# A change to a kernel

A Trainium2 kernel in raw Bass. Each change is traced through the code before it is run; then its result is given, and at the end why.

## The inputs

The reference program's inputs, by name, type and shape:

~~~text
dense_ctx: float32 [2048, 16]
ids: int32 [2048, 39]
tbl_0: float32 [1250, 16]
tbl_1: float32 [1250, 16]
tbl_2: float32 [125000, 16]
tbl_3: float32 [125000, 16]
tbl_4: float32 [12500, 16]
tbl_5: float32 [125000, 16]
tbl_6: float32 [125000, 16]
tbl_7: float32 [125000, 16]
tbl_8: float32 [1250, 16]
tbl_9: float32 [12500, 16]
tbl_10: float32 [12500, 16]
tbl_11: float32 [12500, 16]
tbl_12: float32 [12500, 16]
tbl_13: float32 [12500, 16]
tbl_14: float32 [1000, 16]
tbl_15: float32 [1000, 16]
tbl_16: float32 [125000, 16]
tbl_17: float32 [12500, 16]
tbl_18: float32 [1000, 16]
tbl_19: float32 [1000, 16]
tbl_20: float32 [1250, 16]
tbl_21: float32 [12500, 16]
tbl_22: float32 [1250, 16]
tbl_23: float32 [12500, 16]
tbl_24: float32 [12500, 16]
tbl_25: float32 [1250, 16]
tbl_26: float32 [125000, 16]
tbl_27: float32 [125000, 16]
tbl_28: float32 [1250, 16]
tbl_29: float32 [1250, 16]
tbl_30: float32 [12500, 16]
tbl_31: float32 [12500, 16]
tbl_32: float32 [12500, 16]
tbl_33: float32 [125000, 16]
tbl_34: float32 [125000, 16]
tbl_35: float32 [1250, 16]
tbl_36: float32 [125000, 16]
tbl_37: float32 [1250, 16]
tbl_38: float32 [1250, 16]
W_top1: float32 [272, 512]
b_top1: float32 [512]
W_top2: float32 [512, 256]
b_top2: float32 [256]
W_top3: float32 [256, 1]
L0_rec_w0: float32 [39, 39, 128]
L0_rec_w1: float32 [39, 64, 128]
L0_rec_w2: float32 [39, 64, 128]
L0_rec_b0: float32 [128]
L0_rec_b1: float32 [128]
L0_rec_b2: float32 [128]
~~~

## The kernel

This version passes the check below.

~~~python
import concourse.bass as bass
from concourse import mybir
from contextlib import ExitStack
F32 = mybir.dt.float32
F32R = mybir.dt.float32r
I32 = mybir.dt.int32
ALU = mybir.AluOpType
ACT = mybir.ActivationFunctionType
BATCH, NF, D, S, K1 = 2048, 39, 16, 128, 64
DENSE, H1, H2 = 16, 512, 256
GAP = 32
DX = 3 * GAP
TB = 128
TILES = BATCH // TB
DC = 4
CPT = D // DC
N = DC * TB
R2 = 2 * NF
NO = 3
R0 = NO * NF
T0 = 7
LAST0 = 2 * NF
T1 = 20
PAIRS = T1 // 2
PRE = 4
L1B, L2, STEPS = PAIRS - PRE, PAIRS, 2 * PAIRS
SPLIT = {0, 2, 5, 6, 7, 8, 10, 13, 14, 15, 17, 18}
RING = 4
XSLOTS = PAIRS + PRE
TRANSPOSE_AT, X2_AT = 0, 1
ROWS_AT, ROWS_COPY_AT = 2, 3
SUM_AT = [3, 5, 7, 9, 11, 12, 14]
SQUARE_LAG, CONTRACT_LAG = 2, 3
RELU2_AT, RELU1_AT, RELU0_AT = 3, 9, 19
SPL = sorted(SPLIT)
PLAIN = [k for k in range(STEPS) if k not in SPLIT]
NS, NS_PRE = len(SPL), sum(L1B <= k < L2 for k in SPL)
CREDIT = 2
FOLD_CREDIT = 9
Z_CREDIT = 1
AUX = 2 + T0
SCRATCH = 4
SINGLE = 2 * PRE + 1
SINGLE_STEPS = [k for k in range(STEPS) if (k + PRE if k < L1B else k - L1B if k < L2 else k - L2) == SINGLE // 2]
assert all(k in SPLIT for k in SINGLE_STEPS)
PER = dict(step=STEPS * CPT, split=NS * CPT, group=3 * CPT, aux=AUX * CPT)
def step_no(c, k, end=False):
    return PRE + STEPS * c + k - (PRE if end and k >= L2 else 0)
def splits_to(c, k, end=False):
    return NS_PRE + NS * c + sum(s <= k for s in SPL) - (NS_PRE if end and k >= L2 else 0)
def group_no(c, layer, skipped=0):
    return 3 * c + {2: 0, 1: 1, 0: 2}[layer] - skipped
def x_slot(chunk, p):
    return PRE * (chunk % 2) + p if p < PRE else PRE + p
def field(t, j):
    return NF - 1 if t == SINGLE else 2 * t + j - (2 if t > SINGLE else 0)
def fills(T, c, p):
    return 2 * T + c // 2 + 1 if p < PRE else CPT * T + c + 1
def build(nc, ids, tables, x0_dram, sel0_d, inc_d, w0a_d, w0b_d, w1_d, w2_d, b_d, dense_d, wt1_d, wx_d, bt1_d, wt2_d, bt2_d,
          wt3_d, out):
    ctx = ExitStack()
    with ctx:
        def sb(name, shape, dt=F32):
            return ctx.enter_context(nc.sbuf_tensor(name, shape, dt))
        def pb(name, shape):
            return ctx.enter_context(nc.psum_tensor(name, shape, F32))
        def sem(name):
            return ctx.enter_context(nc.semaphore(name))
        ids_sb = sb("ids_sb", [TB, TILES, NF], I32)
        idx = sb("idx", [TB, NF], I32)
        emb = sb("emb", [TB, NF, D])
        emb2 = sb("emb2", [TB, D, 2, NF])
        x2 = sb("x2", [R2, 2, N], F32R)
        sel0 = sb("sel0", [R2, T0 + 1, R0], F32R)
        rows_sb = sb("rows_sb", [NF, 2, N])
        sq = sb("sq", [R0, 2, N])
        xb = sb("xb", [128, XSLOTS, 2, N])
        xk1 = sb("xk1", [128, 2, N])
        xk2 = sb("xk2", [128, N])
        P = sb("P", [128, RING, 2, N])
        Ph = sb("Ph", [128, RING, 2, N], F32R)
        Pl = sb("Pl", [128, RING, 2, N], F32R)
        w0 = sb("w0", [R0, T0, S])
        wp = sb("wp", [128, len(PLAIN), 2, S])
        wh = sb("wh", [128, NS, 2, S], F32R)
        wl = sb("wl", [128, NS, 2, S], F32R)
        bias = sb("bias", [S, 3])
        direct = sb("direct", [128, 3, DC, TB])
        half = sb("half", [128, 2, TB])
        feat = sb("feat", [128, 2, BATCH])
        ident = sb("ident", [128, 128])
        dense = sb("dense", [DX, BATCH], F32R)
        wt3 = sb("wt3", [128, H2 // 128])
        bt1 = sb("bt1", [128, H1 // 128])
        bt2 = sb("bt2", [128, H2 // 128])
        xflat = xb[:, :, :, :].rearrange("p q j n -> p (q j n)")
        at = [0]
        def stage(rows, a, b):
            at[0] += a * b
            return xflat[0:rows, at[0] - a * b:at[0]].rearrange("p (a b) -> p a b", b=b)
        sel0_st, inc = stage(R2, T0 + 1, R0), stage(R0, T0, NF)
        w0a_st, w0b_st = stage(R0, T0, S), stage(R0, T0, S)
        w_st = stage(128, NS, 2 * S).rearrange("p q (j m) -> p q j m", j=2)
        xt = xb[:, :, :, :].rearrange("p q j n -> p (q j) n")
        wt1 = xt[:, 0:2, :]
        wt2 = xt[:, 2:4, :].rearrange("p a (b n) -> p (a b) n", n=H2)
        wx_st = xt[0:DX, 4, :]
        dense_st = xt[0:DX, 8:12, :].rearrange("p t n -> p (t n)")
        y_sb = xt[0:1, 12:16, :].rearrange("p t n -> p (t n)")
        h1 = xt[:, 16:24, :].rearrange("p (u m) n -> p u m n", u=2)
        h2 = xt[:, 24:28, :].rearrange("p (u m) n -> p u m n", u=2)
        assert SPL[5] < L2
        wt1h, wt1l = (v[:, 0:4].rearrange("p q j m -> p (q j m)").rearrange("p (t n) -> p t n", n=H1)
                      for v in (wh, wl))
        wx = wh[0:DX, 4:6].rearrange("p q j m -> p (q j m)")
        ps = pb("ps", [128, 8, N])
        z_ps = ps[:, 0:2, :]
        z0_ps = ps[:, 2, :]
        aux_ps = ps[:, 3:5, :]
        m1_ps, m2_ps, m3_ps = ps[:, 4:8, :], ps[:, 0:2, :], ps[:, 3, :]
        ids_in = sem("ids_in")
        weights_in = sem("weights_in")
        parts_made = sem("parts_made")
        weights_made = sem("weights_made")
        incident = sem("incident")
        idx_ready = sem("idx_ready")
        gathered = sem("gathered")
        high_done = sem("high_done")
        emb2_ready = sem("emb2_ready")
        settled = sem("settled")
        aux_ready = sem("aux_ready")
        aux_read = sem("aux_read")
        rows_written = sem("rows_written")
        rows_settled = sem("rows_settled")
        xb_in = [sem(f"xb_in_{q}") for q in range(XSLOTS)]
        products = sem("products")
        rounded = sem("rounded")
        low_ready = sem("low_ready")
        steps_done = sem("steps_done")
        squares_done = sem("squares_done")
        xk1_ready = sem("xk1_ready")
        xk2_ready = sem("xk2_ready")
        z_read = sem("z_read")
        folds = sem("folds")
        dense_in = sem("dense_in")
        mlp_in = sem("mlp_in")
        mlp_high = sem("mlp_high")
        mlp_low = sem("mlp_low")
        dense_high = sem("dense_high")
        dense_low = sem("dense_low")
        feat_high = sem("feat_high")
        feat_low = sem("feat_low")
        m1_ready = sem("m1_ready")
        m1_read = sem("m1_read")
        m2_ready = sem("m2_ready")
        m2_read = sem("m2_read")
        m3_ready = sem("m3_ready")
        m3_read = sem("m3_read")
        out_done = sem("out_done")
        block = ctx.enter_context(nc.Block())
        def dram_pair(k):
            if k >= L2:
                return w2_d[:, 2 * (k - L2):2 * (k - L2) + 2, :]
            p = (k + PRE) % PAIRS
            return w1_d[:, 2 * p:2 * p + 2, :]
        n_loads = 8 + STEPS
        all_steps = TILES * PER["step"]
        groups = TILES * PER["group"]
        blocks = BATCH // N
        def folds_for(s):
            tiles = (s + 1) * N // TB
            return FOLD_CREDIT + 3 * min(tiles * PER["group"] + 2, groups)
        def ring_left(s):
            return all_steps - RING + 1 + s
        def feat_block(s):
            return feat[:, :, s * N:(s + 1) * N]
        @block.sync
        def _(sp):
            sp.dma_start(ids_sb[:, :, :], ids.rearrange("(t p) f -> p t f", p=TB)).then_inc(ids_in, 16)
            for dst, src in ((w0a_st, w0a_d), (w0b_st, w0b_d), (inc, inc_d), (sel0_st, sel0_d),
                             (bias[:, :], b_d), (wt3[:, :], wt3_d), (bt1[:, :], bt1_d), (bt2[:, :], bt2_d)):
                sp.dma_start(dst, src).then_inc(weights_in, 16)
            for q, k in enumerate(SPL):
                sp.dma_start(w_st[:, q], dram_pair(k)).then_inc(weights_in, 16)
            for q, k in enumerate(PLAIN):
                sp.dma_start(wp[:, q], dram_pair(k)).then_inc(weights_in, 16)
            def write_rows(T, c):
                sp.wait_ge(aux_read, T * PER["aux"] + AUX * c + 2)
                sp.dma_start(x0_dram[c % SCRATCH, 0:NF, :], rows_sb[:, c % 2, :]).then_inc(rows_written, 16)
                sp.wait_ge(rows_written, 16 * (T * CPT + c + 1))
                sp.sem_inc(rows_settled, 1)
            def spread(c, p):
                q = x_slot(c, p)
                for j in range(2):
                    h, h2 = field(2 * p, j), field(2 * p + 1, j)
                    src = x0_dram[c % SCRATCH, h:h2 + 1:h2 - h, :]
                    sp.dma_start(xb[j * K1:(j + 1) * K1, q, :, :], src.unsqueeze(0).broadcast_to([K1, 2, N]))\
                        .then_inc(xb_in[q], 16)
            sp.wait_ge(weights_made, 6)
            sp.wait_ge(parts_made, 2)
            for c in range(2):
                write_rows(0, c)
                for p in range(PRE if c else PAIRS):
                    spread(c, p)
            def tile(T, last=False):
                for c in range(CPT):
                    if not (last and c >= 2):
                        write_rows(T, c + 2)
                    if last and c == CPT - 1:
                        continue
                    for p in range(PAIRS):
                        if last and c == 2 and p < PRE:
                            continue
                        sp.wait_ge(products, T * PER["step"] + step_no(c, L2 + p) + 1 + CREDIT)
                        spread(c + 2 if p < PRE else c + 1, p)
            with sp.Fori(0, TILES - 1) as T:
                tile(T)
            tile(TILES - 1, last=True)
            sp.wait_ge(products, CREDIT + PRE + all_steps - STEPS)
            sp.dma_start(wt1, wt1_d[0:256, :].rearrange("(t p) n -> p t n", p=128)).then_inc(mlp_in, 16)
            sp.dma_start(wt2, wt2_d.rearrange("(t p) n -> p t n", p=128)).then_inc(mlp_in, 16)
            sp.dma_start(wx_st, wx_d).then_inc(mlp_in, 16)
            sp.wait_ge(products, CREDIT + all_steps - (PAIRS - PRE))
            sp.dma_start(dense_st, dense_d).then_inc(dense_in, 16)
            sp.wait_ge(m3_read, BATCH // N)
            sp.dma_start(out.rearrange("(a n) o -> a (n o)", a=1), y_sb).then_inc(out_done, 16)
            sp.wait_ge(out_done, 16)
        @block.gpsimd
        def _(pool):
            for layer in range(3):
                pool.memset(direct[:, layer], 0.0).then_inc(folds, 3)
            pool.memset(ident[:, :], 0.0).then_inc(idx_ready, 1)
            pool.wait_ge(idx_ready, 1)
            pool.affine_select(out=ident[:, :], in_=ident[:, :], compare_op=ALU.not_equal, fill=1.0, base=0,
                               pattern=[[-1, 128]], channel_multiplier=1).then_inc(idx_ready, 1)
            pool.wait_ge(ids_in, 16)
            def settle():
                pool.sem_inc(settled, 1)
            def pick_ids(T):
                settle()
                pool.tensor_copy(idx[:, :], ids_sb[:, bass.ds(T, 1), :].rearrange("p a f -> p (a f)"))\
                    .then_inc(idx_ready, 1)
                pool.wait_ge(idx_ready, T + 3)
                settle()
            def gather(f):
                pool.indirect_dma_start(emb[:, f, :], None, tables[f],
                                        bass.IndirectOffsetOnAxis(ap=idx[:, f:f + 1], axis=0)).then_inc(gathered, 16)
            def split_emb(T):
                pool.wait_ge(gathered, (T + 1) * (16 * NF))
                settle()
                src = emb[:, :, :].rearrange("p f d -> p d f")
                pool.tensor_copy(emb2[:, :, 0, :].bitcast(F32R), src).then_inc(high_done, 1)
                pool.wait_ge(high_done, T + 1)
                pool.tensor_tensor(emb2[:, :, 1, :].bitcast(F32R), src, emb2[:, :, 0, :], ALU.subtract)\
                    .then_inc(emb2_ready, 1)
            def fold(n, layer, T, q):
                rows, col = {0: (slice(0, K1), 0), 1: (slice(K1, S), 0), 2: (slice(0, S), 1)}[layer]
                pool.wait_ge(z_read, Z_CREDIT + n + 1)
                r = direct[rows, layer]
                h = half[rows]
                f = feat[rows, col, bass.ds(T * TB, TB)]
                pool.tensor_tensor(h, r[:, 0:2], r[:, 2:4], ALU.add).then_inc(folds, 1)
                pool.wait_ge(folds, FOLD_CREDIT + 3 * n + 1)
                settle()
                if q == 0:
                    pool.tensor_tensor(f, h[:, 0], h[:, 1], ALU.add).then_inc(folds, 2)
                else:
                    pool.tensor_tensor(f, f, h[:, 0], ALU.add).then_inc(folds, 1)
                    pool.wait_ge(folds, FOLD_CREDIT + 3 * n + 2)
                    settle()
                    pool.tensor_tensor(f, f, h[:, 1], ALU.add).then_inc(folds, 1)
                pool.wait_ge(folds, FOLD_CREDIT + 3 * n + 3)
                settle()
            pick_ids(0)
            for f in range(NF):
                gather(f)
            split_emb(0)
            for g in range(2):
                fold(g, 0, 0, g)
            def tile(T, first=False, last=False):
                if not last:
                    pool.wait_ge(emb2_ready, T + 1)
                    pick_ids(T + 1)
                G = T * PER["group"] + 1
                for c in range(CPT):
                    skipped = int(last and c == CPT - 1)
                    if not (first and c == 0):
                        fold(G + group_no(c, 2, skipped), 2, T - (c == 0), (c - 1) % CPT)
                    if not last and c < 2:
                        for f in range(20 * c, min(20 * c + 20, NF)):
                            gather(f)
                        pool.wait_ge(gathered, 16 * (NF * (T + 1) + min(20 * c + 20, NF)))
                    fold(G + group_no(c, 1, skipped), 1, T, c)
                    if not last and c == 1:
                        pool.wait_ge(aux_ready, T * PER["aux"] + AUX * (c + 2) + 1)
                        split_emb(T + 1)
                    if not (last and c >= 2):
                        fold(G + group_no(c, 0), 0, T + (c + 2) // CPT, (c + 2) % CPT)
            tile(0, first=True)
            with pool.Fori(1, TILES - 1) as T:
                tile(T)
            tile(TILES - 1, last=True)
            fold(TILES * PER["group"] - 1, 2, TILES - 1, CPT - 1)
        @block.scalar
        def _(act):
            act.wait_ge(weights_in, 16 * n_loads)
            act.activation(sel0[:, :, :], sel0_st, ACT.Copy).then_inc(parts_made, 1)
            act.activation(wh[:, :, :, :], w_st, ACT.Copy).then_inc(parts_made, 1)
            act.activation(half[0:1, 0, 0:1], bias[0:1, 0:1], ACT.Copy).then_inc(z_read, Z_CREDIT)
            def copy_x2(T, number, slot):
                act.wait_ge(aux_ready, T * PER["aux"] + number + 1)
                act.activation(x2[:, slot, :], aux_ps[0:R2, number % 2, :], ACT.Copy).then_inc(aux_read, 1)
            def copy_rows(T, number, slot):
                act.wait_ge(aux_ready, T * PER["aux"] + number + 1)
                act.activation(rows_sb[:, slot, :], aux_ps[0:NF, number % 2, :], ACT.Copy).then_inc(aux_read, 1)
            def square(T, number, t):
                rows = LAST0 if t == T0 - 1 else R0
                act.wait_ge(aux_ready, T * PER["aux"] + number + 1)
                act.activation(sq[0:rows, t % 2, :], aux_ps[0:rows, number % 2, :], ACT.Square).then_inc(aux_read, 1)
            def round_(T, s):
                act.wait_ge(products, T * PER["step"] + s + 1 + CREDIT)
                act.activation(Ph[:, s % RING], P[:, s % RING], ACT.Copy).then_inc(rounded, 1)
            def relu(layer, chunk, n, before, z):
                lo, hi = slice(0, K1), slice(K1, S)
                b = bias[:, layer:layer + 1]
                if layer < 2:
                    xk, ready = ((xk1[:, chunk % 2], xk1_ready), (xk2, xk2_ready))[layer]
                    act.activation(xk[lo, :], z[lo], ACT.Relu, bias=b[lo])
                    act.activation(xk[hi, :], z[lo], ACT.Relu, bias=b[lo]).then_inc(ready, 1)
                rows_in = slice(0, S) if layer == 2 else hi
                rows_out = (lo, hi, slice(0, S))[layer]
                act.wait_ge(folds, FOLD_CREDIT + (3 * before + 1 if before is not None else 0))
                act.activation(direct[rows_out, layer].rearrange("p d b -> p (d b)"), z[rows_in], ACT.Relu,
                               bias=b[rows_in]).then_inc(z_read, 1)
            for g in range(2):
                copy_x2(0, AUX * g, g)
                copy_rows(0, AUX * g + 1, g)
                for t in range(T0):
                    square(0, AUX * g + 2 + t, t)
                    s = t - (T0 - PRE - 1)
                    if g and 0 <= s < PRE and L1B + s in SPLIT:
                        round_(0, s)
                act.wait_ge(squares_done, g + 1)
                relu(0, g, g, g - 1 if g else None, z0_ps)
            def tile(T, first=False, last=False):
                G = T * PER["group"] + 1
                for c in range(CPT):
                    end = last and c == CPT - 1
                    no0 = last and c >= 2
                    skipped = int(end)
                    for k in range(STEPS):
                        aux = AUX * (c + 2)
                        if k == X2_AT and not no0:
                            copy_x2(T, aux, c % 2)
                        if k == ROWS_COPY_AT and not no0:
                            act.wait_ge(rows_written, 16 * (T * CPT + c + 1))
                            copy_rows(T, aux + 1, c % 2)
                        if k - SQUARE_LAG in SUM_AT and not no0:
                            t = SUM_AT.index(k - SQUARE_LAG)
                            square(T, aux + 2 + t, t)
                        if k == RELU2_AT and not (first and c == 0):
                            act.wait_ge(steps_done, T * PER["step"] + step_no(c - 1, STEPS - 1) + 1)
                            n = G + group_no(c, 2, skipped)
                            relu(2, c - 1, n, None if first and c == 1 else n - 3 + skipped, z_ps[:, (c - 1) % 2])
                        if k == RELU1_AT:
                            act.wait_ge(steps_done, T * PER["step"] + step_no(c, L1B - 1) + 1)
                            n = G + group_no(c, 1, skipped)
                            relu(1, c, n, None if first and c == 0 else n - 3 + skipped, z_ps[:, c % 2])
                        if k in SPLIT and not (end and L1B <= k < L2):
                            round_(T, step_no(c, k, end))
                        if end and k == L2 + 3:
                            act.wait_ge(mlp_in, 3 * 16)
                            act.wait_ge(steps_done, all_steps - PAIRS)
                            act.activation(wt1h, wt1, ACT.Copy).then_inc(mlp_high, 1)
                            act.activation(wx, wx_st, ACT.Copy).then_inc(mlp_high, 1)
                        if end and k == STEPS - 1:
                            act.wait_ge(dense_in, 16)
                            act.activation(dense[:, :], dense_st, ACT.Copy).then_inc(dense_high, 1)
                        if k == RELU0_AT and not no0:
                            act.wait_ge(squares_done, T * CPT + c + 3)
                            n = G + group_no(c, 0)
                            relu(0, c + 2, n, n - (2 if first and c == 0 else 3), z0_ps)
            tile(0, first=True)
            with act.Fori(1, TILES - 1) as T:
                tile(T)
            tile(TILES - 1, last=True)
            def round_feat(s):
                act.wait_ge(folds, folds_for(s))
                act.wait_ge(steps_done, ring_left(s))
                act.activation(Ph[:, s], feat_block(s), ACT.Copy).then_inc(feat_high, 1)
            for s in range(blocks - 1):
                round_feat(s)
            act.wait_ge(steps_done, all_steps)
            relu(2, CPT - 1, groups - 1, groups - 3, z_ps[:, (CPT - 1) % 2])
            for s in range(blocks + 2):
                if s < blocks:
                    for m in range(H1 // 128):
                        act.wait_ge(m1_ready, 4 * s + m + 1)
                        if s >= 2:
                            act.wait_ge(m2_ready, 2 * (s - 1))
                        act.activation(h1[:, s % 2, m, :], m1_ps[:, m, :], ACT.Relu,
                                       bias=bt1[:, m:m + 1]).then_inc(m1_read, 1)
                if s == 1:
                    round_feat(blocks - 1)
                if 1 <= s <= blocks:
                    for m in range(H2 // 128):
                        act.wait_ge(m2_ready, 2 * (s - 1) + m + 1)
                        if s >= 3:
                            act.wait_ge(m3_ready, s - 2)
                        act.activation(h2[:, (s - 1) % 2, m, :], m2_ps[:, m, :], ACT.Relu,
                                       bias=bt2[:, m:m + 1]).then_inc(m2_read, 1)
                if s >= 2:
                    act.wait_ge(m3_ready, s - 1)
                    act.activation(y_sb[:, (s - 2) * N:(s - 1) * N], m3_ps[0:1, :], ACT.Copy).then_inc(m3_read, 1)
        @block.vector
        def _(dve):
            dve.memset(half[:, 1, 0:1], 0.0).then_inc(products, CREDIT)
            dve.wait_ge(weights_in, 16 * n_loads)
            dve.tensor_tensor(w0a_st, w0a_st, w0b_st, ALU.add).then_inc(weights_made, 1)
            dve.wait_ge(weights_made, 1)
            dve.tensor_scalar(w0[:, :, :], w0a_st, 0.5, None, ALU.mult).then_inc(weights_made, 1)
            dve.wait_ge(parts_made, 2)
            dve.tensor_tensor(wl[:, :, :, :], w_st, wh[:, :, :, :], ALU.subtract).then_inc(weights_made, 1)
            dve.wait_ge(weights_made, 3)
            for k in SINGLE_STEPS:
                q = SPL.index(k)
                dve.tensor_copy(wh[K1:, q, 1, :], wl[K1:, q, 1, :]).then_inc(weights_made, 1)
            dve.wait_ge(incident, 1)
            dve.scalar_tensor_tensor(out=w0[0:NF, 0, :], in0=aux_ps[0:NF, 0, 0:S], scalar=-0.5, in1=w0a_st[0:NF, 0, :],
                                     op0=ALU.mult, op1=ALU.add).then_inc(weights_made, 1)
            def product(T, s, slot, xk):
                dve.tensor_tensor(P[:, s % RING], xb[:, slot], xk.unsqueeze(1).broadcast_to([128, 2, N]), ALU.mult)\
                    .then_inc(products, 1)
            def low(T, s, count):
                dve.wait_ge(rounded, T * PER["split"] + count)
                dve.tensor_tensor(Pl[:, s % RING], P[:, s % RING], Ph[:, s % RING], ALU.subtract)\
                    .then_inc(low_ready, 1)
            dve.wait_ge(xk1_ready, 1)
            for s in range(PRE):
                dve.wait_ge(xb_in[s], 32)
                product(0, s, s, xk1[:, 0])
                if s and L1B + s - 1 in SPLIT:
                    low(0, s - 1, sum(L1B <= q < L1B + s for q in SPL))
            if L2 - 1 in SPLIT:
                low(0, PRE - 1, NS_PRE)
            def tile(T, last=False):
                for c in range(CPT):
                    end = last and c == CPT - 1
                    waiting = None
                    for k in range(STEPS):
                        if end and L1B <= k < L2:
                            if waiting:
                                low(T, *waiting)
                                waiting = None
                            continue
                        s = step_no(c, k, end)
                        if k == L1B:
                            dve.wait_ge(xk1_ready, T * CPT + c + 2)
                        if k == L2:
                            dve.wait_ge(xk2_ready, T * CPT + c + 1)
                        if k < L2:
                            ch, p = (c, PRE + k) if k < L1B else (c + 1, k - L1B)
                            dve.wait_ge(xb_in[x_slot(ch, p)], 32 * fills(T, ch, p))
                        dve.wait_ge(steps_done, T * PER["step"] + s - RING + 1)
                        if k < L1B:
                            product(T, s, x_slot(c, PRE + k), xk1[:, c % 2])
                        elif k < L2:
                            product(T, s, x_slot(c + 1, k - L1B), xk1[:, (c + 1) % 2])
                        else:
                            product(T, s, x_slot(c, k - L2), xk2[:, :])
                        if waiting:
                            low(T, *waiting)
                        waiting = (s, splits_to(c, k, end)) if k in SPLIT else None
                        if end and k == L2 + 5:
                            dve.wait_ge(mlp_high, 2)
                            dve.wait_ge(steps_done, all_steps - PAIRS)
                            dve.tensor_tensor(wt1l, wt1, wt1h, ALU.subtract).then_inc(mlp_low, 1)
                            r = slice(2 * GAP, DX)
                            dve.tensor_tensor(wx[r], wx_st[r], wx[r], ALU.subtract).then_inc(mlp_low, 1)
                    if waiting:
                        low(T, *waiting)
            with dve.Fori(0, TILES - 1) as T:
                tile(T)
            tile(TILES - 1, last=True)
            def low_feat(s):
                dve.wait_ge(steps_done, ring_left(s))
                dve.wait_ge(feat_high, s + 1)
                dve.tensor_tensor(Pl[:, s], feat_block(s), Ph[:, s], ALU.subtract).then_inc(feat_low, 1)
            dve.wait_ge(dense_high, 1)
            r = slice(GAP, 2 * GAP)
            dve.tensor_tensor(dense[r], dense_st[r], dense[r], ALU.subtract).then_inc(dense_low, 1)
            for s in range(blocks):
                low_feat(s)
        @block.tensor
        def _(pe):
            def transposes(number, quarter):
                for d in range(DC):
                    m = pe.transpose(aux_ps[0:R2, number % 2, d * TB:(d + 1) * TB],
                                     emb2[:, quarter * DC + d, :, :].rearrange("p a f -> p (a f)"), ident[:, :])
                m.then_inc(aux_ready, 1)
            def sums(number, t, slot):
                rows = LAST0 if t >= T0 - 1 else R0
                pe.matmul(aux_ps[0:rows, number % 2, :], sel0[:, t, 0:rows], x2[:, slot, :], start=True, stop=True)\
                    .then_inc(aux_ready, 1)
            def contract0(t):
                rows = LAST0 if t == T0 - 1 else R0
                m = pe.matmul(z0_ps, w0[0:rows, t, :], sq[0:rows, t % 2, :], start=t == 0, stop=t == T0 - 1)
                if t == T0 - 1:
                    m.then_inc(squares_done, 1)
            def contract(T, s, k, count, z, start, stop):
                if k not in SPLIT:
                    pe.wait_ge(products, T * PER["step"] + s + 1 + CREDIT)
                    for j in range(2):
                        m = pe.matmul(z, wp[:, PLAIN.index(k), j, :], P[:, s % RING, j, :], start=start and j == 0,
                                      stop=stop and j == 1)
                else:
                    q = SPL.index(k)
                    pe.wait_ge(rounded, T * PER["split"] + count)
                    twice = k in SINGLE_STEPS
                    for j in range(2):
                        for i, w in enumerate((wh,) if twice and j else (wh, wl)):
                            pe.matmul(z, w[:, q, j, :], Ph[:, s % RING, j, :], start=start and i + j == 0, stop=False)
                    pe.wait_ge(low_ready, T * PER["split"] + count)
                    for j in range(2):
                        rows = slice(0, K1 if twice and j else 128)
                        m = pe.matmul(z, wh[rows, q, j, :], Pl[rows, s % RING, j, :], start=False,
                                      stop=stop and j == 1)
                m.then_inc(steps_done, 1)
            pe.wait_ge(weights_in, 16 * n_loads)
            pe.wait_ge(weights_made, 1)
            for t in range(T0):
                m = pe.matmul(aux_ps[0:NF, 0, 0:S], inc[:, t, :], w0a_st[:, t, :], start=t == 0, stop=t == T0 - 1)
            m.then_inc(incident, 1)
            pe.wait_ge(weights_made, 6)
            pe.wait_ge(parts_made, 1)
            pe.wait_ge(idx_ready, 2)
            pe.wait_ge(emb2_ready, 1)
            for g in range(2):
                number = AUX * g
                if g:
                    pe.wait_ge(aux_read, number - 1)
                transposes(number, g)
                pe.wait_ge(aux_read, number + 1)
                sums(number + 1, T0, g)
                for t in range(T0):
                    pe.wait_ge(aux_read, number + 1 + t)
                    sums(number + 2 + t, t, g)
                    if t:
                        if t == 1:
                            pe.wait_ge(z_read, Z_CREDIT + g)
                        pe.wait_ge(aux_read, number + 2 + t)
                        contract0(t - 1)
                    if g and t >= T0 - PRE:
                        s = t - (T0 - PRE)
                        contract(0, s, L1B + s, sum(L1B <= q <= L1B + s for q in SPL), z_ps[:, 0, :], s == 0, False)
                pe.wait_ge(aux_read, AUX * (g + 1))
                contract0(T0 - 1)
            def tile(T, first=False, last=False):
                G = T * PER["group"] + 1
                for c in range(CPT):
                    end = last and c == CPT - 1
                    no0 = last and c >= 2
                    skipped = int(end)
                    z = z_ps[:, c % 2, :]
                    for k in range(STEPS):
                        number = AUX * (c + 2)
                        aux = T * PER["aux"] + number
                        if k == TRANSPOSE_AT and not no0:
                            pe.wait_ge(emb2_ready, T + 1 + (c + 2) // CPT)
                            pe.wait_ge(aux_read, aux - 1)
                            transposes(number, (c + 2) % CPT)
                        if k == ROWS_AT and not no0:
                            pe.wait_ge(aux_read, aux + 1)
                            sums(number + 1, T0, c % 2)
                        if k - CONTRACT_LAG in SUM_AT and not no0:
                            t = SUM_AT.index(k - CONTRACT_LAG)
                            if t == 0:
                                n = G + group_no(c - 1, 0) if not (first and c == 0) else 1
                                pe.wait_ge(z_read, Z_CREDIT + n + 1)
                            pe.wait_ge(aux_read, aux + 3 + t)
                            contract0(t)
                        if k in SUM_AT and not no0:
                            t = SUM_AT.index(k)
                            pe.wait_ge(aux_read, aux + 1 + t)
                            sums(number + 2 + t, t, c % 2)
                        if end and L1B <= k < L2:
                            continue
                        if k == L1B and not (first and c == 0):
                            pe.wait_ge(z_read, Z_CREDIT + G + group_no(c, 2) + 1)
                        if k == L2:
                            pe.wait_ge(z_read, Z_CREDIT + G + group_no(c, 1, skipped) + 1)
                        contract(T, step_no(c, k, end), k, splits_to(c, k, end),
                                 z_ps[:, (c + 1) % 2, :] if L1B <= k < L2 else z, k in (L1B, L2), k in (L1B - 1, STEPS - 1))
            tile(0, first=True)
            with pe.Fori(1, TILES - 1) as T:
                tile(T)
            tile(TILES - 1, last=True)
            pe.wait_ge(mlp_low, 2)
            for s in range(blocks + 2):
                if s < blocks:
                    if s == 0:
                        pe.wait_ge(dense_low, 1)
                    pe.wait_ge(feat_low, s + 1)
                    for m in range(H1 // 128):
                        if s:
                            pe.wait_ge(m1_read, 4 * (s - 1) + m + 1)
                        o_, ms = m1_ps[:, m, :], slice(m * 128, (m + 1) * 128)
                        pe.matmul(o_, wx[:, ms], dense[:, s * N:(s + 1) * N], start=True, stop=False)
                        for t in range(2):
                            for w, x in ((wt1h, Ph), (wt1l, Ph), (wt1h, Pl)):
                                i = pe.matmul(o_, w[:, t, ms], x[:, s, t, :], start=False, stop=t == 1 and x is Pl)
                        i.then_inc(m1_ready, 1)
                if 1 <= s <= blocks:
                    if s == 1:
                        pe.wait_ge(z_read, Z_CREDIT + groups)
                    pe.wait_ge(m1_read, 4 * s)
                    for m in range(H2 // 128):
                        if s >= 2:
                            pe.wait_ge(m2_read, 2 * (s - 2) + m + 1)
                        for t in range(H1 // 128):
                            i = pe.matmul(m2_ps[:, m, :], wt2[:, t, m * 128:(m + 1) * 128], h1[:, (s - 1) % 2, t, :],
                                          start=t == 0, stop=t == H1 // 128 - 1)
                        i.then_inc(m2_ready, 1)
                if s >= 2:
                    pe.wait_ge(m2_read, 2 * (s - 1))
                    if s >= 3:
                        pe.wait_ge(m3_read, s - 2)
                    for t in range(H2 // 128):
                        i = pe.matmul(m3_ps[0:1, :], wt3[:, t:t + 1], h2[:, (s - 2) % 2, t, :],
                                      start=t == 0, stop=t == H2 // 128 - 1)
                    i.then_inc(m3_ready, 1)
def kernel(**inputs):
    import numpy as np
    import concourse.bacc as bacc
    from concourse.bass_utils import run_bass_kernel_spmd
    a = {k: np.ascontiguousarray(v) for k, v in inputs.items()}
    i = np.arange(NF)
    sel0 = np.zeros((2, NF, T0 + 1, NO, NF), np.float32)
    sel0[:, i, T0, 0, i] = 1
    inc = np.zeros((NO, NF, T0, NF), np.float32)
    w = a["L0_rec_w0"]
    w0a = np.zeros((NO, NF, T0, S), w.dtype)
    w0b = np.zeros((NO, NF, T0, S), w.dtype)
    for t in range(T0):
        for r in range(NO):
            offset = NO * t + r
            if offset > NF // 2:
                continue
            j = (i + offset) % NF
            sel0[:, i, t, r, i] = 1
            sel0[:, j, t, r, i] = 1
            w0a[r, :, t] = w[i, j]
            if offset:
                w0b[r, :, t] = w[j, i]
                inc[r, i, t, i] = 1
                inc[r, i, t, j] = 1
    def tiled(w):
        p = w[[field(t, j) for t in range(T1) for j in range(2)]]
        return np.ascontiguousarray(p.reshape(T1, 2 * K1, S).transpose(1, 0, 2))
    def stacked(x):
        p = np.zeros((3, GAP, x.shape[1]), x.dtype)
        p[:, :DENSE] = x
        return p.reshape(DX, -1)
    arrays = {
        "ids": a["ids"],
        "sel0": sel0.reshape(R2, T0 + 1, R0), "inc": inc.reshape(R0, T0, NF),
        "w0a": w0a.reshape(R0, T0, S), "w0b": w0b.reshape(R0, T0, S),
        "w1": tiled(a["L0_rec_w1"]), "w2": tiled(a["L0_rec_w2"]),
        "b": np.ascontiguousarray(np.stack([a["L0_rec_b0"], a["L0_rec_b1"], a["L0_rec_b2"]], axis=1)),
        "dense": stacked(a["dense_ctx"].T),
        "wt1": a["W_top1"], "wx": stacked(a["W_top1"][256:]), "bt1": np.ascontiguousarray(a["b_top1"].reshape(H1 // 128, 128).T),
        "wt2": a["W_top2"], "bt2": np.ascontiguousarray(a["b_top2"].reshape(H2 // 128, 128).T),
        "wt3": np.ascontiguousarray(a["W_top3"].reshape(H2 // 128, 128).T),
    }
    names = list(arrays)
    for f in range(NF):
        arrays[f"tbl_{f}"] = a[f"tbl_{f}"]
    nc = bacc.Bacc("TRN2", target_bir_lowering=False, num_devices=1)
    ap = {k: nc.dram_tensor(f"{k}_in", v.shape, mybir.dt.from_np(v.dtype), kind="ExternalInput").ap()
          for k, v in arrays.items()}
    out = nc.dram_tensor("y_out", (BATCH, 1), F32, kind="ExternalOutput").ap()
    x0_dram = nc.dram_tensor("x0_dram", (SCRATCH, NF, N), F32, kind="Internal").ap()
    build(nc, ap["ids"], [ap[f"tbl_{f}"] for f in range(NF)], x0_dram, *[ap[k] for k in names[1:]], out)
    return run_bass_kernel_spmd(nc, [{f"{k}_in": v for k, v in arrays.items()}], core_ids=[0]).results[0]["y_out"]
~~~

## The check

Each version is built for the chip and then run in the instruction-level simulator with its race detector on. The run must end, and the outputs must be finite and agree with the reference within bounds. A version can fail by a data race, a semaphore race, a deadlock, NaN or inf, wrong values, a read of memory that it has not written, or a refusal by the build. The simulator fills memory that was never written with NaN and refuses most reads of bytes that still belong to an earlier tile.

## Change 1, to the kernel above

~~~diff
--- before.py
+++ after.py
@@ -277,29 +277,47 @@
             split_emb(0)
             for g in range(2):
                 fold(g, 0, 0, g)
-            def tile(T, first=False, last=False):
-                if not last:
-                    pool.wait_ge(emb2_ready, T + 1)
-                    pick_ids(T + 1)
+            def share(c, part):
+                at = [0, 3, 7, 10]
+                n = [10, 10, 10, 9][c]
+                base = 10 * c
+                return range(base + at[part], base + min(at[part + 1], n))
+            def tile(T, first=False, ahead=True, last=False):
                 G = T * PER["group"] + 1
                 for c in range(CPT):
                     skipped = int(last and c == CPT - 1)
+                    def gathers(part):
+                        if c < 2 and first:
+                            for f in list(range(20 * c, min(20 * c + 20, NF)))[part * 7:part * 7 + 7]:
+                                gather(f)
+                        elif c < 2 and not last:
+                            for f in share(c + 2, part):
+                                gather(f)
+                        elif c >= 2 and ahead:
+                            for f in share(c - 2, part):
+                                gather(f)
+                    if first and c == 0:
+                        pool.wait_ge(emb2_ready, 1)
+                        pick_ids(1)
                     if not (first and c == 0):
                         fold(G + group_no(c, 2, skipped), 2, T - (c == 0), (c - 1) % CPT)
-                    if not last and c < 2:
-                        for f in range(20 * c, min(20 * c + 20, NF)):
-                            gather(f)
-                        pool.wait_ge(gathered, 16 * (NF * (T + 1) + min(20 * c + 20, NF)))
+                    gathers(0)
                     fold(G + group_no(c, 1, skipped), 1, T, c)
+                    gathers(1)
+                    if not (last and c >= 2):
+                        fold(G + group_no(c, 0), 0, T + (c + 2) // CPT, (c + 2) % CPT)
+                    gathers(2)
                     if not last and c == 1:
                         pool.wait_ge(aux_ready, T * PER["aux"] + AUX * (c + 2) + 1)
                         split_emb(T + 1)
-                    if not (last and c >= 2):
-                        fold(G + group_no(c, 0), 0, T + (c + 2) // CPT, (c + 2) % CPT)
+                        if ahead:
+                            pool.wait_ge(emb2_ready, T + 2)
+                            pick_ids(T + 2)
             tile(0, first=True)
-            with pool.Fori(1, TILES - 1) as T:
+            with pool.Fori(1, TILES - 2) as T:
                 tile(T)
-            tile(TILES - 1, last=True)
+            tile(TILES - 2, ahead=False)
+            tile(TILES - 1, ahead=False, last=True)
             fold(TILES * PER["group"] - 1, 2, TILES - 1, CPT - 1)
         @block.scalar
         def _(act):
~~~

### Trace

1. The diff, all inside the gpsimd block.
- Removed at the head of `tile`: `pool.wait_ge(emb2_ready, T + 1)` and `pick_ids(T + 1)`. Touches `idx`, `idx_ready`, `emb2_ready`.
- Added `share`, and `tile` gains `ahead`: index ranges of the 39 gathers into `emb`.
- Added `gathers(part)` and a first-tile `pick_ids(1)`. Touches `emb`, `idx`, `gathered`.
- Removed: the 20-gather block and its wait `pool.wait_ge(gathered, 16 * (NF * (T + 1) + min(20 * c + 20, NF)))`.
- The layer-0 fold moves in front of `split_emb(T + 1)`. `pick_ids(T + 2)` follows the split. Touches `folds`, `z_read`, `aux_ready`, `emb2`.
- The loop becomes `Fori(1, TILES - 2)`, with tiles 14 and 15 peeled.

2. Are all 39 fields gathered once per tile?
- `share(0, ·)`: 0-2, 3-6, 7-9. `share(1, ·)`: 10-19. `share(2, ·)`: 20-29. `share(3, ·)` with n=9: 30-32, 33-36, 37-38.
- First tile: c=0 gives a list of 20 cut as 0-6, 7-13, 14-19. c=1 gives a list of 19 cut as 20-26, 27-33, 34-38.
- Tile 0, c=2,3 gathers 0-19 for tile 2. Tile T in 1..13: c=0,1 gather 20-38 for tile T+1, and c=2,3 gather 0-19 for tile T+2.
- Tile 14: c=0,1 gather 20-38 for tile 15, and `ahead=False` stops the rest. Tile 15 gathers nothing.
- That is 16 × 39 gathers in all, each field once.

3. Does `idx` hold the right ids?
- `pick_ids(T + 2)` runs at tile T, c=1. The gathers for tile T+2 follow at c=2,3 of T and c=0,1 of T+1. The next pick comes after `split_emb(T + 2)`.
- `idx_ready`: 2 after the identity, 3 after `pick_ids(0)`. `pick_ids(n)` makes it n+3 and waits for n+3. Picks run 0, 1, 2, ..., 15 in order, the last at T=13.
- The overwrite of `idx` against gathers still reading it: `split_emb(T + 1)` waits `gathered >= (T + 2) * 624` just before, which covers every gather issued.

4. Semaphore `gathered`: can a wait be met by other increments?
- The Trainium skill, "DMA: Bandwidth & Descriptors", warns that DMAs in flight on one semaphore can fill each other's count; a wait that names the total issued is safe from that.
- The only remaining wait is in `split_emb(T + 1)`. At tile 0, c=1: issued are tiles 0 and 1, 78 × 16 = 1248, waited 2 × 624 = 1248.
- Tile 5, c=1: tiles 0..6 issued, 7 × 624, waited 7 × 624. Tile 14: 16 × 624 = 9984 on both sides.
- Gathers for tile T+2 are issued only at c=2, after that wait has passed on the same sequencer. No later increment can reach the wait.
- The removed waits were at 20 and 39 gathers. The one at 39 is repeated by `split_emb`. The one at 20 guarded no reader of `emb`.

5. Is `emb` overwritten while `split_emb` reads it?
- `split_emb(T + 1)` reads `emb` in the `tensor_copy` (`high_done`) and the `tensor_tensor` (`emb2_ready`, value T+2).
- `pool.wait_ge(emb2_ready, T + 2)` follows at once when `ahead`, then `settle()`, the copy and the `idx_ready` wait. The gathers of c=2 come after it.
- Tile 0: `pool.wait_ge(emb2_ready, 1)` precedes the first gathers for tile 1. Tile 14 has no such wait, but no gather follows `split_emb(15)`.
- Write after write on `emb[:, f, :]` between tiles is closed by the `gathered` wait in the split.

6. Is `emb2` overwritten while TensorE transposes it?
- At chunk c TensorE transposes quarter (c+2)%4. Tile T's `emb2` is last read at tile T, c=1 (quarter 3), aux number `T*36 + 27`, whose completion makes `aux_ready` = T*36 + 28.
- The pool waits `T * PER["aux"] + AUX * 3 + 1` = T*36 + 28 immediately before the split, so the last read is done.
- The next read, tile T c=2, is behind `pe.wait_ge(emb2_ready, T + 1 + 1)`.

7. The fold order and counts.
- Folds still run n = G+3c, G+3c+1, G+3c+2 in order, each adding 3 to `folds`. Peeled tile 14 has `last=False`, so it folds as a loop trip does. Constants match the scalar side.

8. Does moving `split_emb(T + 1)` behind the layer-0 fold of c=1 close a cycle?
- That fold has n = G+5 and waits `z_read >= Z_CREDIT + n + 1`, the ScalarE `relu(0, 3, ...)` at c=1, k=19.
- That relu waits `squares_done >= T*4 + 4`. Prologue gives 2, tile 0 c=0 gives 3, c=1 gives 4. So it needs TensorE's `contract0(6)` at c=1, k=14+3=17, not anything in c=2.
- It also waits `folds >= 9 + 3*(n-3) + 1`, from fold G+2, issued at c=0.
- Before it ScalarE runs `round_` up to k=18 of c=1, which needs DVE products. Products at k<6 need `xb` of chunk 1 and k=6..9 need chunk 2 slots p<4. Those are spread at SP c=0, after `write_rows(T, 2)`, whose rows come from TensorE's c=0 transposes. They do not need the new split.
- DVE at s waits `steps_done >= s - 3`, met by TensorE within c=1.
- SP at c=1: `write_rows(T, 3)` needs aux of c=1. Its spreads wait on products of c=1 only.
- So TensorE finishes c=1, ScalarE does the relu, the pool folds, gathers part 2, splits, and TensorE enters c=2 at `emb2_ready >= T + 2`. TensorE stalls there, but no wait points back.
- Does anything in c=1 need a pool action placed after the split? ScalarE's c=1 relus need folds G, G+1 and G+2 only. At tile 0, c=1 the layer-2 relu has `before=None`, the layer-1 relu (n=5) needs fold 2, and the layer-0 relu (n=6) needs fold 3. All are issued at c=0.

9. Neighbours on the pool.
- The gathers sit between folds. Each fold ends with `wait_ge(folds, ... + 3)` and `settle()`, and the gathers touch `idx` and `emb` only, which the folds do not.
- Bursts are now at most 7 DMAs in tile 0 and 4 later, against 20 before. Up to 39 go without an intervening completion wait, the count the prologue issues in a row. They are spaced by folds that wait on a chunk's compute, so the descriptor ring drains between them.
- In the loop, `T + 2` reaches at most 15 in `bass.ds(T, 1)` on `ids_sb`, which has 16 tiles. No operand type changes and no buffer is added.

10. Weighing. Coverage, ids, the shared-semaphore wait, both overwrite hazards and the wait graph all close. The riskiest new access is the gather into `emb[:, 0:10]` for tile T+2 at c=2, right after the split read `emb`. It is closed by `pool.wait_ge(emb2_ready, T + 2)`. The next risk is `gathered` increments in flight across the loop edge, closed because the only wait names the full issued total before any newer gather starts. The version is expected to pass.

Verdict before the run: it passes the check (chance of passing: 82 in 100).

### Result

The version failed with a data race.

~~~text
RaceCondition: Serialization hazard (Pool instruction with Q7 core 4 reading SBUF partitions 64-79 then Pool instruction with Q7 core 0 reading SBUF partitions 64-79): the earlier instruction completes at semaphore $106 >= 736 and engine Pool has only waited for $106 >= 624 when the current instruction issues; two Q7 cores both reading, or both writing, the same 16 SBUF partitions at the same time can corrupt data and hang the Pool engine (seen on trn2 hardware). Make the Pool engine wait for the earlier instruction's completion before it issues the current one.
Earlier instruction:
I-646 :  PL DMACopy out=[dt.float32@emb_set+96:[[624, 128], [1, 16]]] in=[dt.float32@tbl_6_in_set:[[16, 125000], [1, 16]], dt.int32@idx_set+6:[[39, 128], [1, 1]], R[Pool_last_index_644]] queue=qPoolDynamic mode=Copy oob_is_err=True cce_op=AluOpType.bypass single_packet=False ant_dge_precooked=False  update:S[gathered]+=16
Current instruction:
I-648 :  PL TensorTensor wait:S[z_read]>=4 out=[dt.float32@half_set+16384:[[256, 64], [1, 256]]] in=[dt.float32@direct_set+98816:[[1536, 64], [1, 256]], dt.float32@direct_set+99072:[[1536, 64], [1, 256]]] op=AluOpType.add  update:S[folds]++1
~~~

## Trying a fix

The message pairs a gather's read of `idx` on partitions 64-79 by Q7 core 4 with a layer-1 `fold`, whose operands start at partition 64, so core 0 reads the same partitions. In tile 0, chunk 0, `gathers(0)` issues fields 0 to 6: 624 + 7 * 16 = 736, the earlier instruction's count. Pool has waited only for the prologue's 624. The change removed the `gathered` wait that stood between the gathers and this fold; step 4 dismissed it as guarding no reader of `emb`. Every later chunk with gathers has the same gap, which also leaves parts 1 and 2 of the chunk before open. Folds of layers 0 and 2 start at partition 0, where the cores match. A repair must wait for all gathers issued so far before each layer-1 fold.

~~~diff
--- before.py
+++ after.py
@@ -303,4 +303,7 @@
                         fold(G + group_no(c, 2, skipped), 2, T - (c == 0), (c - 1) % CPT)
                     gathers(0)
+                    if ahead or (c < 2 and not last):
+                        issued = 20 * c + 7 if first and c < 2 else (10 * (c + 2) if c < 2 else NF + 10 * (c - 2)) + 3
+                        pool.wait_ge(gathered, 16 * (NF * (T + 1) + issued))
                     fold(G + group_no(c, 1, skipped), 1, T, c)
                     gathers(1)
~~~

Each wait names exactly what has been issued: 46, 66, 81 and 91 gathers in tile 0, then NF * (T + 1) plus 23, 33, 42 and 52. Tile 14 needs only the first two. No newer gather can fill the count, and gathers depend on no later Pool action, so no cycle arises. Parts 1 and 2 precede only operands starting at partition 0. The remaining risk is a second fault in the new gather order across the loop edges, which looks small. Chance of passing: 88 in 100.

The patched version passed the check.

The pass confirms that the waits satisfy the check; it was not run on a chip. The patch cures the fault and keeps the early picks and spread bursts, giving up the overlap of layer-1 folds with outstanding gathers. The cause's "also leaves parts 1 and 2 of the chunk before open" fails at c=2: `split_emb` at c=1 already waited for those. No other place needs mending.

## Why change 1 failed

No bytes are shared. The rule comes from the message: two Q7 cores must not both read, or both write, the same 16 partitions at once. It reports corruption and hangs seen on trn2 (not run on a chip here). The Trainium skill, "GPSIMD Engine Reference", states that consecutive Pool instructions are no barrier between Q7 cores. The original's wait after each burst kept its layer-1 folds clear of the gathers.

The trace in hindsight. Step 9 went wrong: "the gathers touch `idx` and `emb` only, which the folds do not". It assumed that disjoint buffers make two Pool instructions independent. Step 4 called the removed wait at 39 "repeated by `split_emb`", which now comes only after the c=1 folds. Neither step asked what followed the wait: no reader of `emb` needed it there, so it had another purpose. The shapes showed the overlap: `idx` spans 128 partitions, and the fold reads `slice(K1, S)`. Step 9's claim that the descriptor ring "drains" between bursts rested on no wait for `gathered`: the folds wait only for `z_read` and `folds`.

Step 8's figures hold: at tile 0, c=1, G=1, so the layer-1 relu has n=5 and the layer-0 relu n=6. The patched version showed no second fault.

To carry over. When a change removes or moves a completion wait that stood between GpSimd indirect gathers and later GpSimd compute instructions, take every compute instruction that can now issue before the gathers complete, not only the next one. Compare the 16-partition groups that both read, or both write, and the Q7 core that serves each group, counted from the compute operand's start partition. Comparing the buffers is not enough. A fold that puts another Q7 core on partitions that `idx` also spans, as core 0 against core 4 on 64-79 here, must not issue before Pool knows the gathers complete, here by a wait for the full `gathered` count.
